# A change to a kernel

A Trainium2 kernel in raw Bass. Each change is traced through the code before it is run; then its result is given, and at the end why.

## The inputs

From the reference program:

~~~python
kernel_name = 'mk_gps_d1_gnn_r32_65b0d6'
~~~

The reference program's inputs, by name, type and shape:

~~~text
x: float32 [3125, 256]
src: int32 [53125]
dst: int32 [53125]
edge_weight: float32 [53125]
L0_gnn_W: float32 [256, 256]
L0_gnn_b: float32 [256]
L0_mix_Wqkv: float32 [768, 256]
L0_mix_ln1_g: float32 [256]
L0_mix_ln1_b: float32 [256]
L0_mix_W1: float32 [256, 256]
L0_mix_b1: float32 [256]
L0_mix_W2: float32 [256, 256]
L0_mix_b2: float32 [256]
L0_mix_ln2_g: float32 [256]
L0_mix_ln2_b: float32 [256]
L0_ffn_Wr: float32 [256, 8]
L0_ffn_br: float32 [8]
L0_ffn_W1: float32 [8, 256, 512]
L0_ffn_b1: float32 [8, 512]
L0_ffn_W2: float32 [8, 512, 256]
L0_ffn_b2: float32 [8, 256]
L0_ffn_gamma: float32 [256]
L0_ffn_beta: float32 [256]
~~~

## The kernel

This version passes the check below. Parts that the changes do not touch are left out, as marked.

~~~python
import concourse.bass as bass
from concourse import mybir
from contextlib import ExitStack, contextmanager
def gps_layer_program(nc, x, row, col, weight, gnn_wT, gnn_b, qkv_wT, ln1_g, ln1_b, mix_w1T, mix_b1,
                      mix_w2T, mix_b2, ln2_g, ln2_b, router_w, router_b, exp_w1, exp_b1, exp_w2, exp_b2,
                      ffn_g, ffn_b, out, xg_dram):
    f32, bf16, i32, u32 = mybir.dt.float32, mybir.dt.bfloat16, mybir.dt.int32, mybir.dt.uint32
    f32r = mybir.dt.float32r
    ALU, ACT, AX = mybir.AluOpType, mybir.ActivationFunctionType, mybir.AxisListType
    P = 128
    N, C = out.shape
    TILES = x.shape[0] // P
# ... lines 13 to 16 left out
    CC = C // P
# ... lines 18 to 22 left out
    EK = row.shape[1]
    GC = 13
    NG = EK // GC
    LC = 64
    assert NG * GC == EK and NG % 4 == 0 and TILES + GC + (TILES * (P - 1)) // P <= LC
    GS = 4
    SETS = NG // GS
    CH = GS * GC
    QS4, CQ = SETS // 2, 2 * CH
    assert CQ <= P and CH <= P // 2 and QS4 * TILES <= 512 and 2 * SETS * TILES + TILES <= 512 and NG // 2 * TILES <= 512
    HAND = 6
    HANDS = 3
    RC = HANDS * HAND
    ROUNDS = 2 * PAIRS
    COLS = -(-(EK + TILES - 1) // HAND) * HAND
    TAIL = COLS // HAND - ROUNDS * HANDS
    assert TAIL == 2 and COLS <= 512
    VE = P + HH
    NH = TOPK * FJ
    BLK = 2 * P
# ... lines 43 to 45 left out
    assert NBLK == PAIRS and NBLK % 2 == 0 and NH == 8
    ctx = ExitStack()
    with ctx:
        def sb(name, shape, dt=f32):
            return scope.enter_context(nc.sbuf_tensor(name, shape, dt))
        def sem(name):
            return ctx.enter_context(nc.semaphore(name))
# ... lines 53 to 59 left out
        RS = sb("RS", [P, TILES])
# ... lines 61 to 68 left out
        iota_c = sb("iota_c", [P, COLS])
# ... lines 70 to 73 left out
        zeros = sb("zeros", [P, P])
        RW = sb("RW", [P, CC, NE])
        RB = sb("RB", [1, NE])
        mhalf = sb("mhalf", [P, 1])
        scope = ctx.enter_context(ExitStack())
        until_ffn = scope
        XT = sb("XT", [P, CC, 2, P])
# ... lines 81 to 88 stand in the diff
        B1C = sb("B1C", [P, CC])
        iota_i = sb("iota_i", [P, COLS], i32)
# ... lines 91 to 101 stand in the diff
        EROW = sb("EROW", [P, EK], i32)
        ECOL = sb("ECOL", [P, EK], i32)
# ... lines 104 to 129 stand in the diff
        TCH = sb("TCH", [P, SETS, TILES])
        LINC = sb("LINC", [P, SETS, TILES])
        LOFF = sb("LOFF", [P, SETS, TILES])
        LREL = sb("LREL", [P, SETS, TILES])
# ... lines 134 to 140 stand in the diff
        LB = sb("LB", [P, NG, TILES])
        DCB = sb("DCB", [P, NG, TILES])
        NBI = sb("NBI", [P, TILES], i32)
        NBF = sb("NBF", [P, TILES])
        CBI = sb("CBI", [P, TILES])
        CB = sb("CB", [P, TILES])
# ... lines 147 to 164 stand in the diff
        NK = sb("NK", [P, 2, C])
        EXK = sb("EXK", [P, 2, C])
        KS = sb("KS", [P, 2, C])
        NQ = sb("NQ", [P, CC, 2 * P])
        QR = sb("QR", [P, CC, 2 * P])
# ... lines 170 to 212 left out
        W2H = sb("W2H", [P, NH, C], f32r)
        W2L = sb("W2L", [P, NH, C], f32r)
        HFH = [HFH0, sb("HFH1", [P, NH, BLK], f32r)]
        HFL = [HFL0, sb("HFL1", [P, NH, BLK], f32r)]
# ... lines 217 to 222 stand in the diff
        ones_ready = sem("ones_ready")
        pool_const = sem("pool_const")
        dve_const = sem("dve_const")
        stats_done = sem("stats_done")
# ... lines 227 to 238 left out
        oh_made = sem("oh_made")
# ... lines 240 to 251 left out
        rank_read = [sem(f"rank_read{s}") for s in range(2)]
# ... lines 253 to 255 left out
        lh_ready = sem("lh_ready")
        as_ready = sem("as_ready")
        ap_ready = sem("ap_ready")
        oi_ready = [sem(f"oi_ready{s}") for s in range(4)]
        grp_done = sem("grp_done")
        gs_ready = [sem(f"gs_ready{j}") for j in range(2)]
        oj_ready = [sem(f"oj_ready{j}") for j in range(2)]
        placed = [sem(f"placed{j}") for j in range(2)]
        lanes_ready = sem("lanes_ready")
# ... lines 265 to 327 left out
        w1_split = sem("w1_split")
        b2_ready = sem("b2_ready")
        res_ready = sem("res_ready")
        v3_ready = sem("v3_ready")
# ... lines 332 to 338 stand in the diff
        def toks(t, n=P):
            return bass.ds(t * P, n)
# ... lines 341 to 348 stand in the diff
            return next(n for n, (lo, hi) in enumerate(BATCHES) if lo <= t < hi)
        def with_block(b):
            return [t for t in (AHEAD + 2 * b, AHEAD + 2 * b + 1) if t < TILES]
        iota_ps, ew_ps = bank[4][:, 0:P], bank[5][:, 0:EK]
        def first_of(i):
            return isinstance(i, int) and i == 0
        def per_chunk(m, i, s, n):
            return m[:, bass.ds((4 * i + s) * GC, GC)].rearrange("p (k o) -> p k o", o=1).to_broadcast([P, GC, n])
        def per_row(n):
            return iota_ps[:, 0:n].rearrange("p (o m) -> p o m", o=1).to_broadcast([P, GC, n])
        class Chain:
            def __init__(self, eng, s):
                self.eng, self.s, self.n, self.local = eng, s, 0, 0
            def mark(self, ins):
                ins.then_inc(self.s, 1)
                self.n = self.n + 1
                self.local += 1
            def settle(self):
                self.eng.wait_ge(self.s, self.n)
            def link(self, ins):
                self.mark(ins)
                self.settle()
            @contextmanager
            def loop(self, trips, per, first=0):
                base = self.n
                with self.eng.Fori(first, first + trips) as i:
                    self.n, self.local = i * per + (base - first * per), 0
                    yield i
                    assert self.local == per, (self.local, per)
                self.n = base + trips * per
        @block.sync
        def _(sp):
            sp.dma_start(EROW[:, :], row).then_inc(e_in, 16)
            sp.dma_start(ECOL[:, :], col).then_inc(e_in, 16)
            sp.dma_start(EW[:, :], weight).then_inc(e_in, 16)
            for n, (lo, hi) in enumerate(X_PARTS):
                sp.dma_start(X[:, lo * C:hi * C].rearrange("p (t c) -> p t c", c=C),
# ... lines 386 to 393 stand in the diff
                             (FG, ffn_g), (FB, ffn_b), (GNB[:, :], gnn_b)):
                sp.dma_start(dst, src.to_broadcast([P, C])).then_inc(w_in, 16)
            sp.dma_start(B1C[:, :], mix_b1).then_inc(w_in, 16)
            sp.dma_start(RW[:, :, :], router_w.rearrange("(c p) o -> p c o", p=P)).then_inc(w_in, 16)
            sp.dma_start(RB[:, :], router_b).then_inc(w_in, 16)
            def store_xg(h, q, n=2):
                for s in range(n):
                    sp.wait_ge(xg_evac[s], 2 * h + (q + 1))
                sp.dma_start(xg_dram[bass.ds((4 * h + 2 * q) * P, n * P), :].rearrange("(t p) c -> p t c", p=P),
                             XGS[:, q, 0:n, :]).then_inc(xg_out[q], 16)
            with sp.Fori(0, PAIRS // 2) as h:
                store_xg(h, 0)
# ... lines 406 to 411 stand in the diff
                sp.dma_start(FW1A[:, e, :, :], exp_w1[e, :, :].rearrange("(c p) f -> p c f", p=P)).then_inc(up_in, 16)
            sp.wait_ge(topi_ready, 1)
            chosen = [sp.value_load(RI[0:1, e:e + 1], min_val=0, max_val=NE - 1) for e in range(TOPK)]
            for e, v in enumerate(chosen):
                sp.dma_start(FW2[:, e * FJ:(e + 1) * FJ, :], exp_w2[bass.ds(v, 1), :, :].rearrange("e (j p) d -> p (e j) d", p=P)).then_inc(down_in, 16)
            for e, v in enumerate(chosen):
                sp.dma_start(FB2[:, e, :], exp_b2[bass.ds(v, 1), :].to_broadcast([P, C])).then_inc(b2_in, 16)
            def store_out(b, s, rows=P):
                sp.wait_ge(yo_ready[s], b + 1)
                sp.dma_start(out[bass.ds((2 * b + s) * P, rows), :], YO[0:rows, s, :]).then_inc(out_done[s], 16)
            with sp.Fori(0, NBLK) as b:
# ... lines 423 to 425 left out
            for s in range(2):
                sp.wait_ge(out_done[s], 16 * (NBLK + (s == 0)))
        @block.gpsimd
        def _(pool):
            chain = Chain(pool, pool_step)
            chain.mark(pool.iota(iota_i[:, :], pattern=[[1, COLS]], base=0, channel_multiplier=0))
            chain.mark(pool.iota(local_i[:, :], pattern=[[0, 1]], base=0, channel_multiplier=1))
            chain.settle()
# ... lines 434 to 436 left out
            for m in (ident, ones, zeros, before_me, hmask):
                chain.mark(pool.memset(m[:, :], 0.0 if m.name in ("ident", "zeros") else 1.0))
# ... lines 439 to 443 left out
            chain.settle()
# ... lines 445 to 457 left out
            for h in range(2):
# ... lines 459 to 461 left out
                for kind in range(2):
                    for u in range(2):
                        groups = TRI[:, 2 * (kind + 1) + h, u * P // 2:u * P // 2 + CH].rearrange("p (j k) -> p j k", k=GC)
                        chain.mark(pool.affine_select(out=groups, in_=groups, compare_op=ALU.is_ge, fill=0.0,
                                                      base=h * CH + kind * GC - 1, pattern=[[GC, GS], [0, GC]],
                                                      channel_multiplier=-1))
            chain.settle()
            pool.tensor_copy(iota_c[:, :], iota_i[:, :]).then_inc(pool_const, 1)
            def rank_table(n):
                pool.tensor_tensor(MT[:, n, :, :], TP[:, n, :].rearrange("p (b o) -> p b o", o=1).to_broadcast([P, TILES, GC]),
                                   MK[:, :].rearrange("p (o k) -> p o k", o=1).to_broadcast([P, TILES, GC]), ALU.mult).then_inc(m_ready, 1)
# ... lines 473 to 478 stand in the diff
                pool.tensor_tensor(EE[0:P // 2, n, :, :, :],
                                   m[0:P // 2, :, :].rearrange("p s (o b) -> p s o b", o=1).to_broadcast([P // 2, SETS, GS, TILES]),
                                   first_chunk, ALU.mult).then_inc(ee_ready, 1)
            pool.wait_ge(w_in, WEIGHTS_IN)
            chain.link(pool.tensor_tensor(L2B, L2B, GNB[:, :], ALU.add))
            for t in range(TILES):
                pool.wait_ge(xn_ready, t + 1)
                pool.tensor_tensor(X[:, tile(t)], X[:, tile(t)], L2B, ALU.add).then_inc(x_biased, 1)
            def columns_and_rows(i):
                for s in range(4):
# ... lines 489 to 495 stand in the diff
            def gather(c):
                r, at = divmod(c, RC)
                k = at % HAND
                if r and k % 2 == 0:
                    pair = (c - RC) // 2
                    pool.wait_ge(chunk_mm[pair % 2], pair // 2 + 1)
                pool.indirect_dma_start(RING[:, at, :], None, xg_dram,
                                        bass.IndirectOffsetOnAxis(ap=SIX[:, c:c + 1], axis=0)
                                        ).then_inc(gathered[at // HAND], 16)
# ... lines 505 to 507 left out
            for c in range(COLS):
# ... lines 509 to 521 left out
                residuals(t)
                rstd3(t - 2, t % 2)
            rstd3(TILES - 2, 1)
            rstd3(TILES - 1, 0)
        @block.scalar
# ... lines 527 to 532 stand in the diff
            act.activation(SD[:, :], MV[:, :, 1], ACT.Sqrt, bias=eps_ln[:, 0:1]).then_inc(std_ready, 1)
            act.wait_ge(rstd_ready, 1)
            def normalise(t):
                act.activation(XN[:, tile(t)], X[:, tile(t)], ACT.Identity, bias=NM[:, t:t + 1],
                               scale=RS[:, t:t + 1]).then_inc(xn_ready, 1)
            def xg_evacuate(t):
# ... lines 539 to 542 left out
                act.copy(XGS[:, q, s, :], bank[1 + s][:, 0:C]).then_inc(xg_evac[s], 1)
            def xg_tile(t):
# ... lines 545 to 547 left out
                act.copy(XT[:, :, s, :], bank[3 * s][:, 0:C].rearrange("p (c n) -> p c n", n=P)).then_inc(xt_ready[s], 1)
# ... lines 549 to 554 left out
            for t in range(TILES):
                xg_tile(t)
                if t == LB_AFTER:
                    for n in range(2):
                        act.wait_ge(el_done, n + 1)
                        act.copy(LB[:, n * NG // 2:(n + 1) * NG // 2, :],
                                 bank[6 + n][:, 0:NG // 2 * TILES].rearrange("p (g b) -> p g b", b=TILES)).then_inc(lb_ready, 1)
            xg_evacuate(TILES - 2)
# ... lines 563 to 572 stand in the diff
                act.activation(OI[:, s, :, :], LD[:, :, :], ACT.Relu, scale=-1.0, bias=ones[:, 0:1]).then_inc(oi_ready[s], 1)
            def evacuate(i, j):
                act.wait_ge(placed[j], i)
                for u in range(2):
                    s = 2 * j + u
                    act.wait_ge(grp_done, 4 * i + (s + 1))
# ... lines 579 to 592 stand in the diff
                act.wait_ge(g_done[s], PAIRS + (s == 0))
            def loop_a(i, slots):
                m = len(slots)
                act.wait_ge(a_tp, i + 1)
                if i:
                    act.wait_ge(q_done, i)
                act.copy(XT[:, :, 0:m, :], bank[0][:, 0:m * C].rearrange("p (s c n) -> p c s n", c=CC, n=P)).then_inc(a_xt, 1)
# ... lines 600 to 602 left out
                for s in slots:
                    act.wait_ge(kv_done[s], i + 1)
                    nk = act.activation(NK[:, s, :], bank[2 + s][:, 0:C], ACT.Relu, scale=-1.0)
# ... lines 606 to 608 left out
                    act.copy(VX[:, s, :, 0:P], bank[2 + s][:, C:2 * C].rearrange("p (c n) -> p c n", n=P))
                act.wait_ge(nk_ready, i + 1)
                act.activation(EXK[:, 0:m, :], NK[:, 0:m, :], ACT.Exp, scale=-1.0).then_inc(ek_ready, 1)
# ... lines 612 to 616 left out
                act.activation(NQ[:, :, 0:n], q, ACT.Relu, scale=-1.0).then_inc(nq_ready, 1)
                act.activation(QR[:, :, 0:n], q, ACT.Relu)
                act.wait_ge(nq_ready, i + 1)
                act.activation(EQ[:, :, 0:n], NQ[:, :, 0:n], ACT.Exp, scale=-1.0).then_inc(eq_ready, 1)
# ... lines 621 to 626 left out
            def b_normalise(i, slots):
# ... lines 628 to 630 left out
                for s in slots:
                    ins = act.activation(XS[:, s, :], TX[:, s, :], ACT.Identity, bias=NM2[:, s:s + 1],
                                         scale=RS2[:, 0, s:s + 1])
                ins.then_inc(x1_ready, 1)
            def b_hidden(i, slots):
# ... lines 636 to 640 left out
                for c in range(CC):
                    ins = act.activation(XT[:, c, 0:len(slots), :], turned[:, :, c, :], ACT.Identity,
                                         bias=L1B[:, c:c + 1], scale=L1G[:, c:c + 1])
# ... lines 644 to 670 left out
            def ffn_deviation(n):
                lo, hi = BATCHES[n]
                act.wait_ge(f_var, n + 1)
                act.activation(SD[:, lo:hi], MV[:, lo:hi, 1], ACT.Sqrt, bias=eps_ln[:, 0:1]).then_inc(f_sd, 1)
            def ffn_normalise(ts):
                for t in ts:
                    act.wait_ge(f_rstd, batch_of(t) + 1)
                    act.activation(XN[:, tile(t)], X[:, tile(t)], ACT.Identity, bias=NM[:, t:t + 1],
                                   scale=RS[:, t:t + 1]).then_inc(f_xn, 1)
            def ffn_high(ts):
                for t in ts:
                    act.wait_ge(f_tp, t + 1)
                    act.copy(QH[:, :, toks(t)], turned_tile(t).rearrange("p (c n) -> p c n", n=P)).then_inc(f_qh, 1)
# ... lines 684 to 721 left out
        def _(dve):
# ... lines 723 to 740 left out
            def tile_statistics(t, done):
                V.bn_stats(ST[:, bass.ds(t * 6, 6)], X[:, tile(t)]).then_inc(done, 1)
# ... lines 743 to 750 left out
            dve.wait_ge(e_in, 48)
            chain.link(V.tensor_scalar(EBI[:, :], EROW[:, :], 7, None, ALU.arith_shift_right))
            chain.link(V.tensor_copy(EBF[:, :], EBI[:, :]))
            for b in range(TILES):
                V.tensor_scalar(OH[:, b, :], EBF[:, :], iota[:, b:b + 1], None, ALU.is_equal).then_inc(oh_made, 1)
            for n, (lo, hi) in enumerate(X_PARTS):
                dve.wait_ge(x_in[n], 16)
                for t in range(lo, hi):
# ... lines 759 to 761 left out
            chain.settle()
# ... lines 763 to 765 left out
            NQ01 = 2 * SETS * TILES
            dve.wait_ge(prefix_done, 1)
            chain.mark(V.tensor_copy(flat2(F01I), bank[4][:, 0:NQ01]))
            chain.mark(V.tensor_scalar(NBF[:, :], bank[4][:, NQ01:NQ01 + TILES], float(P - 1), None, ALU.add))
            chain.settle()
            dve.wait_ge(std_ready, 1)
            chain.link(V.reciprocal(RS[:, :], SD[:, :]))
            V.scalar_tensor_tensor(out=NM[:, :], in0=MV[:, :, 0], scalar=-1.0, in1=RS[:, :],
                                   op0=ALU.mult, op1=ALU.mult).then_inc(rstd_ready, 1)
            chain.mark(V.tensor_scalar(flat2(F01I), flat2(F01I), 7, None, ALU.arith_shift_right))
            chain.mark(V.tensor_copy(NBI[:, :], NBF[:, :]))
            chain.settle()
            chain.mark(V.tensor_copy(flat2(F01), flat2(F01I)))
            chain.mark(V.tensor_scalar(NBI[:, :], NBI[:, :], 7, None, ALU.arith_shift_right))
            chain.settle()
# ... lines 781 to 783 left out
            chain.settle()
            chain.mark(V.tensor_tensor_scan(flat(LINC), flat(RS8), flat(TCH), 0.0, ALU.mult, ALU.add))
            chain.mark(V.tensor_tensor_scan(CBI[:, :], ones[:, 0:TILES], NBF[:, :], 0.0, ALU.mult, ALU.add))
            chain.settle()
            chain.mark(V.tensor_tensor(flat(LOFF), flat(LINC), flat(TCH), ALU.subtract))
            chain.mark(V.tensor_tensor(CB[:, :], CBI[:, :], NBF[:, :], ALU.subtract))
            chain.settle()
            chain.mark(V.tensor_tensor(flat(LREL), flat(LOFF), F0, ALU.subtract))
            chain.mark(V.tensor_tensor(CBD[:, :], CB[:, :], ident[:, 0:TILES], ALU.mult))
            chain.settle()
            chain.mark(V.scalar_tensor_tensor(out=flat(S0), in0=flat(LREL), scalar=float(P), in1=bank[7][:, 0:SETS * TILES],
                                              op0=ALU.mult, op1=ALU.add))
            chain.mark(V.tensor_reduce(CBP[:, :], CBD[:, :], AX.X, ALU.add))
            chain.settle()
            chain.link(V.tensor_copy(flat(S0I), flat(S0)))
            for half, mask in ((0, P - 1), (1, (LC - 1) * P)):
                rows = flat(S0I)[half * P // 2:(half + 1) * P // 2, :]
                chain.mark(V.tensor_scalar(rows, rows, mask, None, ALU.bitwise_and))
            chain.settle()
            V.tensor_copy(flat(TP), flat(S0I)).then_inc(tp_ready, 1)
            V.tensor_scalar(CMP[:, :], iota_c[:, :], CBP[:, 0:1], None, ALU.is_ge).then_inc(bid_cmp, 1)
            chain.link(V.tensor_tensor(DC[:, :, :], CB[:, :].rearrange("p (o b) -> p o b", o=1).to_broadcast([P, SETS, TILES]),
# ... lines 806 to 815 stand in the diff
                    dve.wait_ge(lb_ready, n + 1)
                    dve.wait_ge(ed_done, n + 1)
                    part = slice(n * half, (n + 1) * half)
                    V.scalar_tensor_tensor(out=DCB[:, part, :].rearrange("p g b -> p (g b)"),
                                           in0=LB[:, part, :].rearrange("p g b -> p (g b)"), scalar=local_p[:, 0:1],
                                           in1=bank[6 + n][:, 0:half * TILES], op0=ALU.is_le, op1=ALU.mult).then_inc(ed_read, 1)
# ... lines 822 to 824 left out
                for u in range(2):
                    of_u = JMAP[u * LC:(u + 1) * LC, :].rearrange("p (g u) -> p g u", u=2)[:, :, u]
                    chain.mark(V.tensor_copy(JPAIR[u * LC:(u + 1) * LC, :], of_u))
                chain.settle()
            def column_buckets():
                dve.wait_ge(bid_sum, 1)
                whole = ROUNDS * RC
                chain.link(V.tensor_scalar(BID[0:1, 0:ROUNDS, 0:RC], bank[6][0:1, 0:whole].rearrange("p (r c) -> p r c", c=RC),
                                           -1.0, float(C), ALU.add, ALU.mult))
                V.tensor_scalar(BID[0:1, ROUNDS, 0:COLS - whole], bank[6][0:1, whole:COLS],
                                -1.0, float(C), ALU.add, ALU.mult).then_inc(bid_ready, 1)
                dve.wait_ge(bid_ready, 1)
            def slot_rank(g):
                at = lambda s: bass.ds((2 * g + s) * GC, GC)
                so_far = chain.n
                for s in range(2):
# ... lines 841 to 888 stand in the diff
            dve.wait_ge(table_done, 1)
            chain.mark(V.tensor_copy(SW[:, :], bank[6][:, 0:COLS]))
            chain.link(V.tensor_copy(SPI[:, :], bank[7][:, 0:COLS]))
            chain.mark(V.tensor_scalar(SLI[:, :], SPI[:, :], P - 1, None, ALU.bitwise_and))
            V.tensor_scalar(SIX[:, :], SPI[:, :], 7, None, ALU.arith_shift_right).then_inc(slots_ready, 1)
            chain.settle()
            chain.link(V.tensor_copy(SLO[:, :], SLI[:, :]))
            def targets(r, cols=RC):
                _, base = nc.values_load_multi_w_load_instructions(
                    BID[0:1, bass.ds(r, 1), 0:cols].rearrange("p a c -> p (a c)"), engines=[mybir.EngineType.DVE],
                    min_val=0, max_val=(TILES - 1) * C,
                    skip_runtime_bounds_check_because="BID counts the buckets whose first column is at or before the "
                    "column, less one: the first bucket starts at column 0, so it lies in 0 .. TILES - 1, times C")
                return base
            def select(t, k):
                at = bass.ds(t * HAND + k, 1)
                ins = V.tensor_scalar(SEL[:, t % 2, k, :], iota[:, :], SLO[:, at], SW[:, at], ALU.is_equal, ALU.mult)
                if k == HAND - 1:
                    ins.then_inc(sel_ready, 1)
            def add(base, c):
                pair, half = divmod(c, 2)
                if half == 0:
                    dve.wait_ge(chunk_mm[pair % 2], pair // 2 + 1)
                if c:
                    dve.wait_ge(x_added, c)
                xt = X[:, bass.ds(base[c % RC], C)]
                V.tensor_tensor(xt, bank[6 + pair % 2][:, half * C:(half + 1) * C], xt, ALU.add).then_inc(x_added, 1)
            def hand(base, r, h, ks=range(HAND)):
                t = r * HANDS + h
                for k in ks:
                    add(base, t * HAND + k)
                    if t + 2 < COLS // HAND:
# ... lines 921 to 960 left out
            def b_attend(i, slots):
# ... lines 962 to 965 left out
                ps = lambda s: bank[1 + s][:, 0:CC * VE].rearrange("p (c n) -> p c n", n=VE)
# ... lines 967 to 978 left out
            def b_x1(i, slots):
# ... lines 980 to 982 left out
                V.scalar_tensor_tensor(out=NM2[:, 0:n], in0=MV2[:, 0, 0:n, 0], scalar=-1.0, in1=RS2[:, 0, 0:n],
                                       op0=ALU.mult, op1=ALU.mult).then_inc(nm1, 1)
# ... lines 985 to 1035 left out
            def batch_variance(n):
                lo, hi = BATCHES[n]
                dve.wait_ge(f_stats, hi)
                mean_and_variance(lo, hi).then_inc(f_var, 1)
            def batch_rstd(n):
                lo, hi = BATCHES[n]
                dve.wait_ge(f_sd, n + 1)
                chain.link(V.reciprocal(RS[:, lo:hi], SD[:, lo:hi]))
                V.scalar_tensor_tensor(out=NM[:, lo:hi], in0=MV[:, lo:hi, 0], scalar=-1.0, in1=RS[:, lo:hi],
                                       op0=ALU.mult, op1=ALU.mult).then_inc(f_rstd, 1)
# ... lines 1046 to 1072 left out
            V.tensor_scalar(MEANR[:, :], bank[4][0:1, 0:C], 1.0 / N, None, ALU.mult).then_inc(mean_ready, 1)
# ... lines 1074 to 1129 left out
            def mix_b2():
                dve.wait_ge(b2_in, 16 * TOPK)
                chain.link(V.tensor_scalar(B2C[:, :], FB2[:, 0, :], WB[:, 0:1], None, ALU.mult))
                V.scalar_tensor_tensor(out=B2C[:, :], in0=FB2[:, 1, :], scalar=WB[:, 1:2], in1=B2C[:, :],
                                       op0=ALU.mult, op1=ALU.add).then_inc(b2_ready, 1)
# ... lines 1135 to 1149 left out
            def out_norm(b, s):
# ... lines 1151 to 1155 left out
                V.scalar_tensor_tensor(out=YO[:, s, :], in0=YN[:, s, :], scalar=RS3[:, s:s + 1], in1=X[:, tile(2 * b + s)],
                                       op0=ALU.mult, op1=ALU.add).then_inc(yo_ready[s], 1)
# ... lines 1158 to 1184 left out
        def _(pe):
# ... lines 1186 to 1190 left out
            NQ01 = 2 * SETS * TILES
# ... lines 1192 to 1194 left out
            T.matmul(bank[7][:, 0:SETS * TILES], zerosb[0:CQ, :], any_row(SETS * TILES), start=True, stop=False)
            for b in range(TILES):
                pe.wait_ge(oh_made, b + 1)
                for s in range(QS4):
                    ins = T.matmul(bank[6][0:CQ, s * TILES + b:s * TILES + b + 1], OH[:, b, s * CQ:(s + 1) * CQ], onesb[:, 0:1],
# ... lines 1200 to 1217 left out
            of_sets = bank[7][:, 0:SETS * TILES].rearrange("p (s h b) -> p h s b", h=2, b=TILES)
            of_groups = bank[4][:, 0:2 * SETS * TILES].rearrange("p (n s h b) -> p n h s b", n=2, h=2, b=TILES)
# ... lines 1220 to 1226 left out
            for s in range(QS4 - 1):
                lo, n = 2 * (s + 1), SETS - 2 * (s + 1)
                sets = CNT[0:CQ, s:s + 1, :].to_broadcast([CQ, n, TILES])
                for kind in range(2):
                    at = (kind * SETS + lo) * TILES
                    T.matmul(bank[4][:, at:at + n * TILES], onesb[0:CQ, :], sets, **add)
                T.matmul(bank[7][:, lo * TILES:SETS * TILES], onesb[0:CQ, :], sets, **add)
            T.matmul(bank[4][:, 0:NQ01 + TILES], zerosb[0:CQ, :], any_row(NQ01 + TILES), start=False, stop=True)
            T.matmul(bank[7][:, 0:SETS * TILES], zerosb[0:CQ, :], any_row(SETS * TILES), start=False, stop=True).then_inc(prefix_done, 1)
            def rank(g):
                pe.wait_ge(m_ready, 2 * g // GS + 1)
                for s in range(2):
# ... lines 1239 to 1245 stand in the diff
                pe.wait_ge(ee_ready, n + 1)
                for half in range(2):
                    if n:
                        pe.wait_ge(lb_ready, half + 1)
                    T.matmul(bank[6 + half][:, 0:NG // 2 * TILES], ones[0:P // 2, :],
                             EE[0:P // 2, n, half * SETS // 2:(half + 1) * SETS // 2, :, :].rearrange("p s j b -> p (s j b)"),
                             start=True, stop=True).then_inc(done, 1)
            def bucket_of_columns():
                pe.wait_ge(bid_cmp, 1)
                pe.wait_ge(ed_read, 2)
                T.matmul(bank[6][0:1, 0:COLS], ones[0:TILES, 0:1], CMP[0:TILES, :], start=True, stop=True).then_inc(bid_sum, 1)
# ... lines 1257 to 1259 left out
            ranked = 0
            for t in range(TILES):
                xg_tile(t)
                if t == EL_AFTER:
                    spread(0, el_done)
                if t == ED_AFTER:
# ... lines 1266 to 1282 stand in the diff
                for k in range(GC):
                    ins = T.matmul(bank[s][:, 0:P], AS[:, s, k, :], OI[:, s, k, :], start=(k == 0), stop=(k == GC - 1))
                ins.then_inc(grp_done, 1)
            def place(i, j):
                pe.wait_ge(gs_ready[j], i + 1)
# ... lines 1288 to 1302 stand in the diff
            T.matmul(bank[6][:, 0:COLS], zeros[:, :], iota_c[:, :], start=False, stop=True)
            T.matmul(bank[7][:, 0:COLS], zeros[:, :], iota_c[:, :], start=False, stop=True).then_inc(table_done, 1)
            def hand(r, h, js=range(HAND // 2)):
                t = r * HANDS + h
                for j in js:
                    pair = t * (HAND // 2) + j
# ... lines 1309 to 1311 left out
                    if pair >= 2:
                        pe.wait_ge(x_added, 2 * (pair - 1))
                    for u in range(2):
                        k = 2 * j + u
                        ins = T.matmul(bank[6 + pair % 2][:, u * C:(u + 1) * C], SEL[:, t % 2, k, :], RING[:, h * HAND + k, :],
                                       start=True, stop=True)
                    ins.then_inc(chunk_mm[pair % 2], 1)
            pe.wait_ge(w_in, WEIGHTS_IN)
            pe.wait_ge(slots_ready, 1)
            T.matmul(bank[4][:, 0:CC * VE], zeros[:, :], iota_c[:, 0:CC * VE], start=True, stop=False)
# ... lines 1322 to 1362 left out
            T.matmul(bank[4][:, 0:CC * VE], zeros[:, :], iota_c[:, 0:CC * VE], start=False, stop=True).then_inc(kv_summed, 1)
# ... lines 1364 to 1380 left out
            def b_hidden(i, slots):
# ... lines 1382 to 1385 left out
                for h in range(CC):
                    for c in range(CC):
                        ins = T.matmul(bank[5][:, h * 2 * P:h * 2 * P + n], W1[:, c, h * P:(h + 1) * P],
                                       XT[:, c, 0:len(slots), :], start=(c == 0), stop=(c == CC - 1))
                ins.then_inc(h_done, 1)
            def b_project(i, slots):
# ... lines 1392 to 1394 left out
                for s in slots:
                    for h in range(CC):
                        T.matmul(bank[3 + s][:, 0:C], HS[:, h, s, :], W2[:, h, :], start=(h == 0), stop=False)
                    for c in range(CC):
# ... lines 1399 to 1404 stand in the diff
            b_transpose(0, (0, 1))
            b_hidden(0, (0, 1))
            def b_step(i, following):
                r = i + PAIRS
# ... lines 1409 to 1432 left out
            def scaled_sum(n):
                lo, hi = BATCHES[n]
                pe.wait_ge(f_rstd, n + 1)
                for t in range(lo, hi):
                    rows = P if t < TILES - 1 else LAST
                    T.matmul(bank[4][0:1, 0:C], RS[0:rows, t:t + 1], X[0:rows, tile(t)], start=(t == 0), stop=False)
            def stay_busy(into, times):
                for _ in range(times):
                    T.matmul(into[:, 0:COLS], zeros[:, :], iota_c[:, :], start=True, stop=True)
# ... lines 1442 to 1465 left out
            def up(b, n, width):
                s = n % UPS
                e, j = divmod(n, FJ)
                f, at = slice(j * P, (j + 1) * P), bass.ds(b * BLK, width)
# ... lines 1470 to 1548 left out
~~~

## The check

Each version is built for the chip and then run in the instruction-level simulator with its race detector on. The run must end, and the outputs must be finite and agree with the reference within bounds. A version can fail by a data race, a semaphore race, a deadlock, NaN or inf, wrong values, a read of memory that it has not written, or a refusal by the build. The simulator fills memory that was never written with NaN and refuses most reads of bytes that still belong to an earlier tile.

## Change 1, to the kernel above

~~~diff
--- before.py
+++ after.py
@@ -81,8 +81,6 @@
         XGS = sb("XGS", [P, 2, 2, C])
         QKVW = sb("QKVW", [P, CC, 3 * C])
         GW = sb("GW", [P, CC, C])
-        W1 = sb("W1", [P, CC, C])
-        W2 = sb("W2", [P, CC, C])
         L1G = sb("L1G", [P, CC])
         L1B = sb("L1B", [P, CC])
         GNB = sb("GNB", [P, C])
@@ -91,11 +89,6 @@
         local_p = sb("local_p", [P, 1])
         local_i = sb("local_i", [P, 1], i32)
         hmask = sb("hmask", [P, VE])
-        SW = sb("SW", [P, COLS])
-        SPI = sb("SPI", [P, COLS], i32)
-        SLI = sb("SLI", [P, COLS], i32)
-        SLO = sb("SLO", [P, COLS])
-        SIX = sb("SIX", [P, COLS], i32)
         BID = sb("BID", [1, ROUNDS + 1, -(-RC // 4) * 4], i32)
         VX = sb("VX", [P, 2, CC, VE])
         scope = ctx.enter_context(ExitStack())
@@ -104,26 +97,32 @@
         EW = sb("EW", [P, EK])
         EBI = sb("EBI", [P, EK], i32)
         EBF = sb("EBF", [P, EK], bf16)
-        ELO = sb("ELO", [P, EK], i32)
-        EPCI = sb("EPCI", [P, EK], i32)
+        LANE = sb("LANE", [P, EK])
+        LCOL = sb("LCOL", [P, EK])
         EPC = sb("EPC", [P, EK])
+        ECOLF, EROWF, EBIGF = LCOL, LANE, sb("EBIGF", [P, EK])
         SLOT = sb("SLOT", [P, EK])
         SLOTI = EBI
         TMPI = sb("TMPI", [P, EK], i32)
-        LANE = sb("LANE", [P, EK])
-        LCOL = sb("LCOL", [P, EK])
         JMAP = sb("JMAP", [P, NG])
         JPAIR = sb("JPAIR", [P, NG // 2])
+        OH = sb("OH", [P, TILES, EK], bf16)
+        MT = sb("MT", [P, SETS, TILES, GC], bf16)
+        SELJ = sb("SELJ", [P, GS, P], bf16)
+        PRD = sb("PRD", [P, 2, TILES, GC])
+        LH = sb("LH", [P, 4, GC, LC])
+        OI = sb("OI", [P, 4, GC, P])
+        GSW = sb("GSW", [P, 2, P])
+        GSP = sb("GSP", [P, 2, P])
+        OJ = sb("OJ", [P, 2, COLS])
         sort_scope = scope
         scope = ctx.enter_context(ExitStack())
-        OH = sb("OH", [P, TILES, EK], bf16)
         CNT = sb("CNT", [P, QS4, TILES], bf16)
         TRI = sb("TRI", [P, 6, P], bf16)
         PLACE = sb("PLACE", [P, GS, GC])
         MKF = sb("MKF", [P, GC])
         MK = sb("MK", [P, GC], bf16)
         J1 = sb("J1", [P, GS])
-        SELJ = sb("SELJ", [P, GS, P], bf16)
         RS8 = sb("RS8", [P, SETS, TILES])
         F01I = sb("F01I", [P, 2, SETS, TILES], i32)
         F01 = sb("F01", [P, 2, SETS, TILES])
@@ -134,7 +133,6 @@
         S0 = sb("S0", [P, SETS, TILES])
         S0I = sb("S0I", [P, SETS, TILES], i32)
         TP = sb("TP", [P, SETS, TILES], bf16)
-        MT = sb("MT", [P, SETS, TILES, GC], bf16)
         DC = sb("DC", [P, SETS, TILES])
         DD = sb("DD", [P, SETS, TILES])
         EE = sb("EE", [P, 2, SETS, GS, TILES])
@@ -147,18 +145,19 @@
         CBD = sb("CBD", [P, TILES])
         CBP = sb("CBP", [P, 1])
         CMP = sb("CMP", [P, COLS])
-        PRD = sb("PRD", [P, 2, TILES, GC])
         scope.close()
         scope = sort_scope
-        LH = sb("LH", [P, 4, GC, LC])
         AS = sb("AS", [P, 4, GC, P])
-        OI = sb("OI", [P, 4, GC, P])
         LD = sb("LD", [P, GC, P])
-        GSW = sb("GSW", [P, 2, P])
-        GSP = sb("GSP", [P, 2, P])
-        OJ = sb("OJ", [P, 2, COLS])
         scope.close()
         scope = until_ffn
+        SW = sb("SW", [P, COLS])
+        SPI = sb("SPI", [P, COLS], i32)
+        SLI = sb("SLI", [P, COLS], i32)
+        SLO = sb("SLO", [P, COLS])
+        SIX = sb("SIX", [P, COLS], i32)
+        W1 = sb("W1", [P, CC, C])
+        W2 = sb("W2", [P, CC, C])
         QT = sb("QT", [P, CC, TILES * P])
         RING = sb("RING", [P, RC, C])
         SEL = sb("SEL", [P, 2, HAND, P])
@@ -217,6 +216,9 @@
         bank = [ctx.enter_context(nc.psum_tensor(f"bank{n}", [P, 512], f32)) for n in range(8)]
         x_in = [sem(f"x_in{n}") for n in range(2)]
         w_in = sem("w_in")
+        w12_in = sem("w12_in")
+        epc_ready = sem("epc_ready")
+        parts_ready = sem("parts_ready")
         gw_in = sem("gw_in")
         e_in = sem("e_in")
         iota_ready = sem("iota_ready")
@@ -332,7 +334,7 @@
         rs3_ready = sem("rs3_ready")
         yo_ready = [sem(f"yo_ready{s}") for s in range(2)]
         out_done = [sem(f"out_done{s}") for s in range(2)]
-        WEIGHTS_IN = 16 * 14
+        WEIGHTS_IN = 16 * 12
         block = ctx.enter_context(nc.Block())
         def tile(t):
             return bass.ds(t * C, C)
@@ -341,8 +343,13 @@
         X_PARTS = ((0, TILES // 2), (TILES // 2, TILES))
         BATCHES = ((0, 6), (6, 14), (14, 22), (22, TILES))
         AHEAD = 8
-        EL_AFTER, LB_AFTER, ED_AFTER, COLUMNS_AT, BID_AFTER, BID_AT = 7, 9, 11, 9, 17, 13
+        EL_AFTER, LB_AFTER, ED_AFTER, COLUMNS_AT, BID_AFTER, BID_AT = 6, 8, 9, 7, 13, 10
         RANKS_PER_TILE = (2, 3)
+        EARLY_RANKS = 12
+        EARLY_STEPS = EARLY_RANKS // 2
+        assert 4 * EARLY_STEPS == 2 * EARLY_RANKS
+        def rank_bank(g, s):
+            return bank[(4 if g < EARLY_RANKS else 6) + s]
         def turned_tile(t):
             return bank[t if t < 4 else 6 + t % 2][:, 0:C]
         def batch_of(t):
@@ -386,8 +393,6 @@
                              x[lo * P:hi * P, :].rearrange("(t p) c -> p t c", p=P)).then_inc(x_in[n], 16)
             sp.dma_start(GW[:, :, :], gnn_wT.rearrange("(c p) o -> p c o", p=P)).then_inc(gw_in, 16)
             sp.dma_start(QKVW[:, :, :], qkv_wT.rearrange("(c p) o -> p c o", p=P)).then_inc(w_in, 16)
-            sp.dma_start(W1[:, :, :], mix_w1T.rearrange("(c p) o -> p c o", p=P)).then_inc(w_in, 16)
-            sp.dma_start(W2[:, :, :], mix_w2T.rearrange("(c p) o -> p c o", p=P)).then_inc(w_in, 16)
             sp.dma_start(L1G[:, :], ln1_g).then_inc(w_in, 16)
             sp.dma_start(L1B[:, :], ln1_b).then_inc(w_in, 16)
             for dst, src in ((B2R, mix_b2), (L2G, ln2_g), (L2B, ln2_b),
@@ -406,6 +411,8 @@
                 store_xg(h, 1)
             store_xg(PAIRS // 2, 0, n=1)
             sp.wait_ge(slots_ready, 1)
+            sp.dma_start(W1[:, :, :], mix_w1T.rearrange("(c p) o -> p c o", p=P)).then_inc(w12_in, 16)
+            sp.dma_start(W2[:, :, :], mix_w2T.rearrange("(c p) o -> p c o", p=P)).then_inc(w12_in, 16)
             sp.dma_start(FB1A[:, :, :], exp_b1.rearrange("e p j -> p e j")).then_inc(up_in, 16)
             for e in range(NE):
                 sp.wait_ge(chunk_mm[0], (e + 1) * (RC // 2))
@@ -473,6 +480,9 @@
             pool.wait_ge(tp_ready, 1)
             for n in range(SETS):
                 rank_table(n)
+            pool.wait_ge(parts_ready, 1)
+            chain.link(pool.tensor_tensor(EPC[:, :], ECOLF[:, :], EROWF[:, :], ALU.add))
+            pool.tensor_tensor(EPC[:, :], EPC[:, :], EBIGF[:, :], ALU.add).then_inc(epc_ready, 1)
             pool.wait_ge(dd_ready, 1)
             first_chunk = PLACE[0:P // 2, :, 0:1].rearrange("p (o j) k -> p o j k", o=1).to_broadcast([P // 2, SETS, GS, TILES])
             for n, m in enumerate((LOFF, DD)):
@@ -489,7 +499,11 @@
                     pool.wait_ge(lh_ready, 4 * i + (s + 1))
                     if not first_of(i):
                         pool.wait_ge(grp_done, 4 * i + (s - 3))
-                    pool.tensor_tensor(AS[:, s, :, LC:2 * LC], LH[:, s, :, :], per_chunk(EPC, i, s, LC), ALU.mult).then_inc(ap_ready, 1)
+                    columns = pool.tensor_tensor(AS[:, s, :, LC:2 * LC], LH[:, s, :, :], per_chunk(EPC, i, s, LC), ALU.mult)
+                    if s % 2:
+                        columns = pool.tensor_tensor(AS[:, s, :, 0:LC], LH[:, s, :, :], per_chunk(EW, i, s, LC), ALU.mult)
+                    columns.then_inc(ap_ready, 1)
+            pool.wait_ge(epc_ready, 1)
             columns_and_rows(0)
             with pool.Fori(1, NG // 4) as i:
                 columns_and_rows(i)
@@ -527,6 +541,11 @@
         def _(act):
             act.wait_ge(pool_const, 1)
             act.activation(warm[0:1, 0:1], eps_ln[0:1, 0:1], ACT.Sqrt)
+            act.wait_ge(e_in, 48)
+            act.activation(ECOLF[:, :], ECOL[:, :], ACT.Copy, scale=float(P))
+            act.copy(EROWF[:, :], EROW[:, :])
+            act.wait_ge(oh_made, 1)
+            act.activation(EBIGF[:, :], EBF[:, :], ACT.Copy, scale=-float(P)).then_inc(parts_ready, 1)
             act.wait_ge(counted, 1)
             act.copy(CNT[0:CQ, :, :], bank[6][0:CQ, 0:QS4 * TILES].rearrange("p (s b) -> p s b", b=TILES)).then_inc(cnt_ready, 1)
             act.wait_ge(aggr_done, 1)
@@ -563,10 +582,10 @@
             xg_evacuate(TILES - 1)
             chain = Chain(act, act_step)
             act.wait_ge(lanes_ready, 1)
-            def lanes(i, s):
+            def lanes(i, s, other):
                 if not first_of(i):
                     act.wait_ge(grp_done, 4 * i + (s - 3))
-                act.wait_ge(oi_ready[2 - s], i + s // 2)
+                act.wait_ge(oi_ready[other], i + s // 2)
                 for k in range(GC):
                     ins = act.activation(LD[:, k, :], iota[:, :], ACT.Abs, scale=-1.0, bias=LANE[:, bass.ds((4 * i + s) * GC + k, 1)])
                 chain.link(ins)
@@ -579,14 +598,18 @@
                     act.copy(GSW[u * LC:(u + 1) * LC, j, :], bank[s][0:LC, 0:P])
                     ins = act.copy(GSP[u * LC:(u + 1) * LC, j, :], bank[s][LC:2 * LC, 0:P])
                 ins.then_inc(gs_ready[j], 1)
-            def sort_step(i, before=True):
-                lanes(i, 0)
-                if before:
-                    evacuate(i - 1, 1)
-                lanes(i, 2)
+            def sort_step(i):
+                lanes(i, 0, 2)
+                evacuate(i - 1, 1)
+                lanes(i, 2, 0)
                 evacuate(i, 0)
-            sort_step(0, before=False)
-            with chain.loop(NG // 4 - 1, 2, first=1) as i:
+            lanes(0, 1, 2)
+            lanes(0, 2, 1)
+            evacuate(0, 0)
+            with chain.loop(EARLY_STEPS - 1, 2, first=1) as i:
+                sort_step(i)
+            act.wait_ge(lanes_ready, 2)
+            with chain.loop(NG // 4 - EARLY_STEPS, 2, first=EARLY_STEPS) as i:
                 sort_step(i)
             evacuate(NG // 4 - 1, 1)
             for s in range(2):
@@ -806,10 +829,6 @@
                                        LREL[:, :, :], ALU.subtract))
             V.tensor_tensor(DD[:, :, 1:TILES], DC[:, :, 1:TILES], DC[:, :, 0:TILES - 1], ALU.subtract)
             V.tensor_copy(DD[:, :, 0:1], DC[:, :, 0:1]).then_inc(dd_ready, 1)
-            chain.mark(V.tensor_scalar(ELO[:, :], EROW[:, :], P - 1, None, ALU.bitwise_and))
-            chain.link(V.tensor_scalar(EPCI[:, :], ECOL[:, :], 7, None, ALU.arith_shift_left))
-            chain.link(V.tensor_tensor(TMPI[:, :], EPCI[:, :], ELO[:, :], ALU.bitwise_or))
-            chain.link(V.tensor_copy(EPC[:, :], TMPI[:, :]))
             def group_columns():
                 half = NG // 2
                 for n in range(2):
@@ -841,48 +860,71 @@
                     dve.wait_ge(rank_done[s], g + 1)
                     if g:
                         dve.wait_ge(dve_step, so_far - 1 + s)
-                    V.tensor_tensor(PRD[:, s, :, :], bank[4 + s][:, 0:TILES * GC].rearrange("p (b k) -> p b k", k=GC),
+                    V.tensor_tensor(PRD[:, s, :, :], rank_bank(g, s)[:, 0:TILES * GC].rearrange("p (b k) -> p b k", k=GC),
                                     OH[:, :, at(s)], ALU.mult).then_inc(rank_read[s], 1)
                 for s in range(2):
                     dve.wait_ge(rank_read[s], g + 1)
                     chain.mark(V.tensor_reduce(SLOT[:, at(s)], PRD[:, s, :, :].rearrange("p b k -> p k b"), AX.X, ALU.add))
-            for g in range(NG // 2):
+            def slots_of(lo, hi):
+                at = slice(lo * GC, hi * GC)
+                chain.settle()
+                chain.link(V.tensor_copy(SLOTI[:, at], SLOT[:, at]))
+                chain.mark(V.tensor_scalar(TMPI[:, at], SLOTI[:, at], 7, None, ALU.arith_shift_right))
+                chain.mark(V.tensor_scalar(SLOTI[:, at], SLOTI[:, at], P - 1, None, ALU.bitwise_and))
+                chain.settle()
+                chain.mark(V.tensor_copy(LCOL[:, at], TMPI[:, at]))
+                V.tensor_copy(LANE[:, at], SLOTI[:, at]).then_inc(lanes_ready, 1)
+                chain.settle()
+            def local_columns(i, s):
+                if not first_of(i):
+                    dve.wait_ge(ap_ready, 4 * i + (s - 3))
+                    if s % 2 == 0:
+                        dve.wait_ge(as_ready, 2 * i + (s // 2 - 1))
+                V.tensor_tensor(LH[:, s, :, :], per_row(LC), per_chunk(LCOL, i, s, LC), ALU.is_equal).then_inc(lh_ready, 1)
+            def edge_lanes(i, s):
+                if not first_of(i):
+                    dve.wait_ge(grp_done, 4 * i + (s - 3))
+                V.tensor_tensor(OI[:, s, :, :], per_row(P), per_chunk(LANE, i, s, P), ALU.is_equal).then_inc(oi_ready[s], 1)
+            def edge_weights(i, s):
+                dve.wait_ge(lh_ready, 4 * i + (s + 1))
+                if not first_of(i):
+                    dve.wait_ge(grp_done, 4 * i + (s - 3))
+                V.tensor_tensor(AS[:, s, :, 0:LC], LH[:, s, :, :], per_chunk(ew_ps, i, s, LC), ALU.mult).then_inc(as_ready, 1)
+            def pair_columns(i, j):
+                dve.wait_ge(placed[j], i)
+                V.tensor_scalar(OJ[:, j, :], iota_c[:, :], JPAIR[:, bass.ds(2 * i + j, 1)], None, ALU.is_equal).then_inc(oj_ready[j], 1)
+            def pair_operands(i, j):
+                for s in (2 * j, 2 * j + 1):
+                    local_columns(i, s)
+                edge_lanes(i, 2 * j + 1)
+                edge_weights(i, 2 * j)
+                pair_columns(i, j)
+            for g in range(EARLY_RANKS):
                 if g == COLUMNS_AT:
                     group_columns()
                 if g == BID_AT:
                     column_buckets()
                 slot_rank(g)
-            chain.settle()
-            chain.link(V.tensor_copy(SLOTI[:, :], SLOT[:, :]))
-            chain.mark(V.tensor_scalar(TMPI[:, :], SLOTI[:, :], 7, None, ALU.arith_shift_right))
-            chain.mark(V.tensor_scalar(SLOTI[:, :], SLOTI[:, :], P - 1, None, ALU.bitwise_and))
-            chain.settle()
             chain.mark(V.tensor_copy(iota_ps, iota[:, :]))
             chain.mark(V.tensor_copy(ew_ps, EW[:, :]))
-            chain.mark(V.tensor_copy(LCOL[:, :], TMPI[:, :]))
-            V.tensor_copy(LANE[:, :], SLOTI[:, :]).then_inc(lanes_ready, 1)
-            chain.settle()
+            dve.wait_ge(epc_ready, 1)
+            slots_of(0, 2 * EARLY_RANKS)
             dve.wait_ge(lanes_ready, 1)
-            def pair_operands(i, j):
-                pair = (2 * j, 2 * j + 1)
-                for s in pair:
-                    if not first_of(i):
-                        dve.wait_ge(ap_ready, 4 * i + (s - 3))
-                    if not first_of(i):
-                        dve.wait_ge(as_ready, 4 * i + (s - 3))
-                    V.tensor_tensor(LH[:, s, :, :], per_row(LC), per_chunk(LCOL, i, s, LC), ALU.is_equal).then_inc(lh_ready, 1)
-                for s in reversed(pair):
-                    if not first_of(i):
-                        dve.wait_ge(grp_done, 4 * i + (s - 3))
-                    if s == pair[1]:
-                        V.tensor_tensor(OI[:, s, :, :], per_row(P), per_chunk(LANE, i, s, P), ALU.is_equal).then_inc(oi_ready[s], 1)
-                for s in pair:
-                    dve.wait_ge(lh_ready, 4 * i + (s + 1))
-                    V.tensor_tensor(AS[:, s, :, 0:LC], LH[:, s, :, :], per_chunk(ew_ps, i, s, LC), ALU.mult).then_inc(as_ready, 1)
-                dve.wait_ge(placed[j], i)
-                V.tensor_scalar(OJ[:, j, :], iota_c[:, :], JPAIR[:, bass.ds(2 * i + j, 1)], None, ALU.is_equal).then_inc(oj_ready[j], 1)
-            pair_operands(0, 0)
-            pair_operands(0, 1)
+            local_columns(0, 0)
+            edge_lanes(0, 0)
+            edge_weights(0, 0)
+            local_columns(0, 1)
+            slot_rank(EARLY_RANKS)
+            local_columns(0, 2)
+            local_columns(0, 3)
+            edge_weights(0, 2)
+            edge_lanes(0, 3)
+            pair_columns(0, 0)
+            for g in range(EARLY_RANKS + 1, NG // 2):
+                slot_rank(g)
+            slots_of(2 * EARLY_RANKS, NG)
+            pair_columns(0, 1)
+            dve.wait_ge(lanes_ready, 2)
             with dve.Fori(1, NG // 4) as i:
                 pair_operands(i, 0)
                 pair_operands(i, 1)
@@ -1239,7 +1281,7 @@
                     G = 2 * g + s
                     if g:
                         pe.wait_ge(rank_read[s], g)
-                    ps = bank[4 + s][:, 0:TILES * GC]
+                    ps = rank_bank(g, s)[:, 0:TILES * GC]
                     T.matmul(ps, before_me[:, :], OH[:, :, G * GC:(G + 1) * GC], start=True, stop=False)
                     T.matmul(ps, SELJ[:, G % GS, :], MT[:, G // GS, :, :], start=False, stop=True).then_inc(rank_done[s], 1)
             def spread(n, done):
@@ -1266,17 +1308,13 @@
                     spread(1, ed_done)
                 if t == BID_AFTER:
                     bucket_of_columns()
-                while ranked < min(NG // 2, RANKS_PER_TILE[0] * (t + 1) // RANKS_PER_TILE[1]):
+                while ranked < min(EARLY_RANKS, RANKS_PER_TILE[0] * (t + 1) // RANKS_PER_TILE[1]):
                     rank(ranked)
                     ranked += 1
-            while ranked < NG // 2:
-                rank(ranked)
-                ranked += 1
             pe.wait_ge(bid_ready, 1)
-            T.matmul(bank[6][:, 0:COLS], zeros[:, :], iota_c[:, :], start=True, stop=False)
-            T.matmul(bank[7][:, 0:COLS], zeros[:, :], iota_c[:, :], start=True, stop=False)
             def group(i, s):
-                pe.wait_ge(as_ready, 4 * i + (s + 1))
+                if s % 2 == 0:
+                    pe.wait_ge(as_ready, 2 * i + (s // 2 + 1))
                 pe.wait_ge(ap_ready, 4 * i + (s + 1))
                 pe.wait_ge(oi_ready[s], i + 1)
                 pe.wait_ge(gs_ready[s // 2], i)
@@ -1288,15 +1326,22 @@
                 pe.wait_ge(oj_ready[j], i + 1)
                 T.matmul(bank[6][:, 0:COLS], GSW[:, j, :], OJ[:, j, :], start=False, stop=False, skip_group_check=True)
                 T.matmul(bank[7][:, 0:COLS], GSP[:, j, :], OJ[:, j, :], start=False, stop=False, skip_group_check=True).then_inc(placed[j], 1)
-            def sort_step(i, before=True):
+            def sort_step(i):
                 group(i, 0)
                 group(i, 1)
-                if before:
-                    place(i - 1, 1)
+                place(i - 1, 1)
                 group(i, 2)
                 group(i, 3)
                 place(i, 0)
-            sort_step(0, before=False)
+            rank(EARLY_RANKS)
+            for s in range(4):
+                group(0, s)
+                if EARLY_RANKS + 1 + s < NG // 2:
+                    rank(EARLY_RANKS + 1 + s)
+            for s in range(2):
+                pe.wait_ge(rank_read[s], NG // 2)
+                T.matmul(bank[6 + s][:, 0:COLS], zeros[:, :], iota_c[:, :], start=True, stop=False)
+            place(0, 0)
             with pe.Fori(1, NG // 4) as i:
                 sort_step(i)
             place(NG // 4 - 1, 1)
@@ -1399,6 +1444,7 @@
                         T.matmul(bank[3 + s][:, c * P:(c + 1) * P], XT[:, c, s, :], ident[:, :], start=False, stop=False, skip_group_check=True)
                     ins = T.matmul(bank[3 + s][:, 0:C], ones[0:1, :], B2R[0:1, :], start=False, stop=True)
                 ins.then_inc(y_done, 1)
+            pe.wait_ge(w12_in, 32)
             b_attend(0, (0, 1))
             hand(PAIRS, 2)
             b_attend(1, (0, 1))
~~~

### Trace

1. Hunks in order.
- `W1`, `W2`, `SW`, `SPI`, `SLI`, `SLO`, `SIX` move to after the sort scope. `ELO` and `EPCI` go. `ECOLF`/`EROWF` alias `LCOL`/`LANE`; `EBIGF` is new.
- `OH`, `MT`, `SELJ`, `PRD` move into the outer sort scope, and `LH`, `OI`, `GSW`, `GSP`, `OJ`, already in it, move ahead of the inner scope; only `AS` and `LD` overlay the inner scope.
- New semaphores `w12_in`, `epc_ready`, `parts_ready`; `WEIGHTS_IN` = 16*12; new schedule constants; `rank_bank` gives banks 4/5 for g<12, else 6/7.
- SP loads `W1`/`W2` after `slots_ready`.
- Pool builds `EPC` and writes `AS[:, s, :, 0:LC]` for odd s.
- ACT makes the float parts; `lanes` takes `other`; its loop is split.
- DVE: `slots_of` runs twice; step 0 is interleaved with ranks.
- PE: late ranks between groups, later zeroing of banks 6/7, wait on `w12_in`.

2. Sizes. `store_xg(PAIRS // 2, 0, n=1)` implies TILES = 2*PAIRS+1; the LC assert and even PAIRS cap this at TILES=25, PAIRS=12, taken here. `TAIL == 2` gives COLS=444, so EK=416, NG=32, SETS=8, 16 ranks, 8 sort steps.

3. `w_in` loads left: `QKVW`, `L1G`, `L1B`, six broadcasts, `B1C`, `RW`, `RB` = 12, matching 192. `pe.wait_ge(w12_in, 32)` precedes `b_hidden` and `b_project`, the printed readers of `W1`/`W2`.

4. `EPC`. It is col*128 + row − 128*(row>>7), equal to the old `(col<<7)|(row&127)`; values stay near 410,000, below 2^24, and `EBF` ≤ 24 is exact in bf16. ACT waits `e_in` 48, and `oh_made` 1, which follows the linked write of `EBF`. `parts_ready` sits on the third activation; the Trainium skill, "PSUM — Partial Sum Buffer", states the ScalarE queue is strict FIFO and that engine-attached increments fire on completion. Can `slots_of` overwrite `LCOL`/`LANE` while Pool still adds them? `dve.wait_ge(epc_ready, 1)` comes first, and the first add is linked. Pool's operands are all SBUF (`EW`, not `ew_ps`). On int32 input to a scaled `ACT.Copy`, the Trainium skill does not say.

5. Early schedule, cycle? PE has issued 2(t+1)//3 ranks after tile t: 7 at t=10, 12 at t=17.
- `spread(0)` at t=6 needs `ee_ready`; Pool needs `parts_ready`, which needs only `oh_made`.
- ACT copies `LB` at t=8; `spread(1)` at t=9 waits on that.
- `group_columns` (g=7) follows `slot_rank(6)`, fed by rank 6 at t=10, and gives `ed_read` 2 for t=13.
- `column_buckets` (g=10) follows ranks 8 (t=13) and 9 (t=14), and `bid_sum` from t=13.
Every wait is fed by an earlier PE instruction.

6. Banks 6/7 for ranks 12–15. `pe.wait_ge(bid_ready, 1)` and the earlier `ed_read` 2 cover the previous DVE reads. `rank(g)` waits `rank_read[s] >= g`, so rank 13 follows the read of rank 12. The zeroing matmuls wait `rank_read[s] >= 16` and carry `start=True` before `place(0, 0)`. `iota_ps` and `ew_ps` are written to banks 4/5 after `slot_rank(11)` waited `rank_read` 12, and no later rank targets those banks.

7. Step 0 by hand.
- `group(0,0)`: `as_ready` 1, `ap_ready` 1, `oi_ready[0]` 1, all produced without `rank(12)` or any group.
- `rank(13)` needs `slot_rank(12)`, which needs `rank(12)`, already issued.
- `group(0,1)`: `ap_ready` 2, `oi_ready[1]` from `lanes(0, 1, 2)` (its wait is ≥0).
- `rank(14)` needs `slot_rank(13)`; the DVE lines before it wait only `lh_ready` 3 and `placed[0]` ≥0.
- `group(0,2)`: `as_ready` 2, `oi_ready[2]` from `lanes(0, 2, 1)`, whose wait `oi_ready[1] >= 1` frees `LD`.
- `group(0,3)`: `edge_lanes(0, 3)`.
The chain runs through to `place(0, 0)`.

8. Mixed incrementers. `oi_ready[0]`: DVE first; ACT's increment at i=1 follows `grp_done` 1, hence PE's wait for 1. `lanes(1,2,0)` waits 2, reachable only with ACT's own increment. `oi_ready[1]`: ACT first; DVE's increment at i=1 follows `grp_done` 2, which needed ACT's. Each wait has one meaning.

9. Banks 0–3 against ACT's xg reads. `group(0,1)` and `group(0,2)` write banks 1 and 2, read by `xg_evacuate`; both get `oi_ready` from ACT after `xg_evacuate(TILES - 1)`. `group(0,0)` lost its ACT-sourced wait; bank 0 is read by the `XT` copy of an even tile. PE's `xg_tile` is left out. The printed loop has no tail after t=24, so the product that consumes `XT` of tile 24 lies inside the loop, behind the `xt_ready` that copy increments.

10. Steady counts. `as_ready` is 2i+1 after s=0 and 2i+2 after s=2; `group` waits 2i+s//2+1 (15, 16 at i=7). `local_columns(1,0)` waits `as_ready` 1 and `ap_ready` 1; `(1,2)` waits 2 and 3; `(7,2)` waits 14 and 27. Odd s has only Pool readers of `LH`, covered by `ap_ready` on the second instruction; both Pool instructions stay within their own partitions. `grp_done` 4i+s−3 guards each `AS` and `OI` rewrite.

11. ACT chain and `LANE`. Two links give n=2; the first loop has n=2i for i=1..5, ending at 12; the second n=2i for i=6,7. Steps up to 5 read groups up to 23, written by `slots_of(0, 24)`; steps 6–7 follow `lanes_ready` 2. DVE waits 2 before its loop, and `LCOL` is settled. `slot_rank(13)` waits the last two marks, the reduces of `slot_rank(12)`, before rewriting `PRD`.

12. `AS`/`LD` over the inner scope. First writes follow `slots_of(0, 24)`. `EE` reads precede `ed_done`, `CMP` precedes `bid_sum`, `LB`/`DCB` are consumed at g=7, `TP` reads precede `epc_ready`. Late ranks read `OH`, `MT`, `SELJ`, `PRD`, all now outside the overlay.

13. New overlay on the edge buffers. `SW`..`SIX` take 5×1776 = 8880 bytes per partition over `EROW`..`LANE`; `W1`/`W2` come next, over `LANE` onward. All are written after `table_done` (the DMAs after `slots_ready`), which follows the last `place`, the last group, and thus the last reads of `EW`, `LANE`, `LCOL`, `EPC`.

14. Space. The sort peak gains `OH` 20,800, `MT` 5,200, `PRD` 2,600, `SELJ` 1,024 and loses 1,664 of edge buffers, 8,880 and the two weights: roughly 15 KiB more per partition. Earlier allocations are left out, so the total cannot be formed.

15. Weighing. No printed line yields a certain fault. What remains open is the SBUF total, then the bank 0 write of `group(0,0)`. The riskiest new accesses are the rank writes into banks 6/7 and their zeroing, closed by `pe.wait_ge(bid_ready, 1)` and `pe.wait_ge(rank_read[s], NG // 2)`, and the `LCOL`/`LANE` aliasing, closed by `dve.wait_ge(epc_ready, 1)`. The version is expected to pass.

Verdict before the run: it passes the check (chance of passing: 70 in 100).

### Result

The version passed the check. It also gave the right result on a Trainium2 chip.

## Why change 1 passed

A near version was refused by the build:

~~~text
ValueError: I-252: Engine Pool is invalid for TensorScalarPtr instruction. Must be DVE. A scalar_tensor_tensor runs only on the Vector engine (DVE), and the compiler refuses the program. Use nc.vector.scalar_tensor_tensor
  line 1586, in kernel: gps_layer_program(nc, *args)
  line 433, in gps_layer_program: @block.gpsimd
  line 481, in _: chain.link(pool.scalar_tensor_tensor(out=EPC[:, :], in0=ECOL[:, :], scalar=float(P), in1=EROW[:, :],
~~~

From that version to this one (the hunks that bear on the fault; one other is left out):

~~~diff
--- before.py
+++ after.py
@@ -98,10 +98,11 @@
         EBI = sb("EBI", [P, EK], i32)
         EBF = sb("EBF", [P, EK], bf16)
+        LANE = sb("LANE", [P, EK])
+        LCOL = sb("LCOL", [P, EK])
         EPC = sb("EPC", [P, EK])
+        ECOLF, EROWF, EBIGF = LCOL, LANE, sb("EBIGF", [P, EK])
         SLOT = sb("SLOT", [P, EK])
         SLOTI = EBI
         TMPI = sb("TMPI", [P, EK], i32)
-        LANE = sb("LANE", [P, EK])
-        LCOL = sb("LCOL", [P, EK])
         JMAP = sb("JMAP", [P, NG])
         JPAIR = sb("JPAIR", [P, NG // 2])
@@ -218,4 +219,5 @@
         w12_in = sem("w12_in")
         epc_ready = sem("epc_ready")
+        parts_ready = sem("parts_ready")
         gw_in = sem("gw_in")
         e_in = sem("e_in")
@@ -479,8 +481,7 @@
             for n in range(SETS):
                 rank_table(n)
-            chain.link(pool.scalar_tensor_tensor(out=EPC[:, :], in0=ECOL[:, :], scalar=float(P), in1=EROW[:, :],
-                                                 op0=ALU.mult, op1=ALU.add))
-            pool.scalar_tensor_tensor(out=EPC[:, :], in0=EBI[:, :], scalar=-float(P), in1=EPC[:, :],
-                                      op0=ALU.mult, op1=ALU.add).then_inc(epc_ready, 1)
+            pool.wait_ge(parts_ready, 1)
+            chain.link(pool.tensor_tensor(EPC[:, :], ECOLF[:, :], EROWF[:, :], ALU.add))
+            pool.tensor_tensor(EPC[:, :], EPC[:, :], EBIGF[:, :], ALU.add).then_inc(epc_ready, 1)
             pool.wait_ge(dd_ready, 1)
             first_chunk = PLACE[0:P // 2, :, 0:1].rearrange("p (o j) k -> p o j k", o=1).to_broadcast([P // 2, SETS, GS, TILES])
@@ -541,4 +542,9 @@
             act.wait_ge(pool_const, 1)
             act.activation(warm[0:1, 0:1], eps_ln[0:1, 0:1], ACT.Sqrt)
+            act.wait_ge(e_in, 48)
+            act.activation(ECOLF[:, :], ECOL[:, :], ACT.Copy, scale=float(P))
+            act.copy(EROWF[:, :], EROW[:, :])
+            act.wait_ge(oh_made, 1)
+            act.activation(EBIGF[:, :], EBF[:, :], ACT.Copy, scale=-float(P)).then_inc(parts_ready, 1)
             act.wait_ge(counted, 1)
             act.copy(CNT[0:CQ, :, :], bank[6][0:CQ, 0:QS4 * TILES].rearrange("p (s b) -> p s b", b=TILES)).then_inc(cnt_ready, 1)
~~~

One of the delicate places is the new build of `EPC`, moved off the DVE. The near version formed it on Pool with `pool.scalar_tensor_tensor(out=EPC[:, :], in0=ECOL[:, :], scalar=float(P), in1=EROW[:, :], ...)`. The build refused it at I-252: "A scalar_tensor_tensor runs only on the Vector engine (DVE)". That rule comes from the message. This version moves the scaling to ScalarE: `ACT.Copy` with `scale=float(P)` into `ECOLF`, a copy into `EROWF`, and `scale=-float(P)` from `EBF` into `EBIGF`. Pool keeps two plain `tensor_tensor` adds on SBUF operands, which the build accepts.

The split needs these two orderings among others, and both are closed. `pool.wait_ge(parts_ready, 1)` holds the adds until the third activation completes, and `chain.link` orders the two adds. `ECOLF` and `EROWF` are the same tensors as `LCOL` and `LANE`, so `slots_of` must not overwrite them before Pool has read them. `dve.wait_ge(epc_ready, 1)` comes before the first `slots_of`. Removing either wait: not run. The value col*128 + row − 128*(row>>7) stays below 2^24, so fp32 holds it exactly. The chip run gave the right result as well.

The trace in hindsight. Step 4 decided it: it recomputed `EPC` and closed the aliasing with `dve.wait_ge(epc_ready, 1)`. It checked Pool's operands for memory but not its opcode, which is what the near version broke.

Step 8 is right in "ACT's increment at i=1 follows `grp_done` 1": `lanes(1, 0, 2)` waits 4*1+(0−3) = 1, so that figure holds, and `lanes(1,2,0)` waits for count 2 of `oi_ready[0]`, which only ACT's own increment reaches. No number is wrong. Step 5 says too little in "`parts_ready`, which needs only `oh_made`": ACT also waits `pool_const` 1 and `e_in` 48 before it; neither closes a cycle.

Step 2 inferred its sizes from asserts; steps 9 and 14 rested on left-out lines. The result settles the SBUF total and int32 input to a scaled `ACT.Copy`; the race detector did not report the bank 0 write.

To carry over. When arithmetic moves from the DVE to Pool, check that Pool may run that instruction: `scalar_tensor_tensor` is refused there, while the float32 `tensor_tensor` adds on SBUF here build. If staging buffers alias tensors written later, find the wait between Pool's last read and that write.
